# A change to a kernel

A Trainium2 kernel in raw Bass. Each change is traced through the code before it is run; then its result is given, and at the end why.

## The inputs

From the reference program:

~~~python
kernel_name = 'mk_cond_resid_d4_seqx_r4_c06ce8'
~~~

The reference program's inputs, by name, type and shape:

~~~text
x: float32 [32, 256, 256]
cond_1024: float32 [32, 256]
L0_cond_W_z: float32 [256, 256]
L0_cond_U_z: float32 [256, 256]
L0_cond_C_z: float32 [256, 256]
L0_cond_b_z: float32 [256]
L0_cond_W_r: float32 [256, 256]
L0_cond_U_r: float32 [256, 256]
L0_cond_C_r: float32 [256, 256]
L0_cond_b_r: float32 [256]
L0_cond_W: float32 [256, 256]
L0_cond_U: float32 [256, 256]
L0_cond_C: float32 [256, 256]
L0_cond_b: float32 [256]
L1_cond_W: float32 [256, 512]
L1_cond_b: float32 [256]
L1_cond_alpha: float32 [256]
L2_cond_W_f: float32 [256, 256]
L2_cond_b_f: float32 [256]
L2_cond_W_i: float32 [256, 256]
L2_cond_b_i: float32 [256]
L2_cond_W_h: float32 [256, 256]
L2_cond_b_h: float32 [256]
L3_cond_base_up: float32 [256, 256]
L3_cond_base_down: float32 [256, 256]
L3_cond_ln_gamma: float32 [256]
L3_cond_ln_beta: float32 [256]
L3_cond_W1: float32 [256, 256]
L3_cond_bias1: float32 [256]
L3_cond_W2: float32 [256, 8192]
L3_cond_bias2: float32 [8192]
~~~

## The kernel

This version passes the check below.

~~~python
import concourse.bass as bass
from concourse import mybir
from contextlib import ExitStack
B, T, D, R = 32, 256, 256, 8
P = 128
HALVES, SLABS, BLK = 2, 4, 32
SLAB = D // SLABS
SLOT = 4
BODY = 2 * SLOT
T_PAD = T + BODY
GB = 4
GROUPS = B // GB
COLS = 2 * T
EPS, LN_EPS = 1e-8, 1e-5
def build_program(nc, io):
    fp32, bf16 = mybir.dt.float32, mybir.dt.bfloat16
    ALU, ACT = mybir.AluOpType, mybir.ActivationFunctionType
    ctx = ExitStack()
    with ctx:
        def sb(name, shape, dt=fp32):
            return ctx.enter_context(nc.sbuf_tensor(name, shape, dt))
        def pb(name, shape):
            return ctx.enter_context(nc.psum_tensor(name, shape, fp32))
        def sem(name):
            return ctx.enter_context(nc.semaphore(name))
        wx = sb("wx", [P, HALVES, SLABS, 3, SLAB])
        cx = sb("cx", [P, HALVES, SLABS, 3, SLAB])
        urz = sb("urz", [P, HALVES, SLABS, 2, SLAB])
        uh = sb("uh", [P, HALVES, SLABS, SLAB])
        wz1 = sb("wz1", [P, HALVES, SLABS, SLAB])
        wh1 = sb("wh1", [P, HALVES, SLABS, SLAB])
        bias_rows = sb("bias_rows", [P, 4, SLAB])
        cond_f = sb("cond_f", [P, HALVES, B])
        leak = sb("leak", [P, HALVES, B])
        const_row = sb("const_row", [P, 4, SLAB])
        rest1 = sb("rest1", [P, 4, SLAB])
        rest2 = sb("rest2", [P, 4, SLAB])
        const_parts = [sb(f"const_part{n}", [P, 4, SLAB], bf16) for n in range(3)]
        ident = sb("ident", [P, P], bf16)
        x_in = sb("x_in", [P, 2, SLOT, HALVES, B])
        r_gate = sb("r_gate", [P, 2, SLAB])
        zero_z = sb("zero_z", [P, 2, SLAB, 2])
        cand_kept = sb("cand_kept", [P, 2, SLAB, 2])
        none_h = sb("none_h", [P, 2, SLAB, 2])
        h_f = sb("h_f", [P, 2, HALVES, B])
        x1_f = sb("x1_f", [P, 2, HALVES, B])
        rh = sb("rh", [P, 2, SLAB])
        rh_f = sb("rh_f", [P, 2, HALVES, B])
        zh = sb("zh", [P, 2, SLAB])
        gate = sb("gate", [P, 2, SLAB])
        gate_f = sb("gate_f", [P, 2, HALVES, B])
        gx = sb("gx", [P, 2, HALVES, B])
        leaked = sb("leaked", [P, 2, HALVES, B])
        pre1 = sb("pre1", [P, 2, HALVES, B])
        h1_f = sb("h1_f", [P, 2, HALVES, B])
        x2 = sb("x2", [P, HALVES, B, T])
        wl2 = sb("wl2", [P, HALVES, 3, HALVES, P])
        bl2 = sb("bl2", [P, 3, HALVES])
        wdown = sb("wdown", [P, HALVES, HALVES, P])
        wup = sb("wup", [P, HALVES, HALVES, P])
        w1 = sb("w1", [P, HALVES, HALVES, P])
        bias1 = sb("bias1", [P, HALVES])
        rank_rows = sb("rank_rows", [P, 4, 512])
        cond_rows = sb("cond_rows", [P, D])
        cond_slab = sb("cond_slab", [P, SLAB])
        gamma = sb("gamma", [P, SLAB])
        beta = sb("beta", [P, SLAB])
        stats = sb("stats", [P, 6])
        mean_var = sb("mean_var", [P, 2])
        var_eps = sb("var_eps", [P, 1])
        std = sb("std", [P, 1])
        rstd = sb("rstd", [P, 1])
        normed = sb("normed", [P, SLAB])
        scaled = sb("scaled", [P, SLAB])
        ada = sb("ada", [P, SLAB])
        ada_f = sb("ada_f", [P, HALVES, B])
        hid_f = sb("hid_f", [P, HALVES, B])
        rank_in = sb("rank_in", [P, 2, R, HALVES, B])
        arena = [sb(f"arena{n}", [P, 8 * COLS]) for n in range(4)]
        w2 = [space[:].rearrange("p (h j n) -> p h j n", h=HALVES, j=SLABS) for space in arena]
        pair = lambda space, at: space[:, 2 * at * COLS:2 * (at + 1) * COLS].rearrange("p (k c) -> p k c", k=2)
        f_t, i_t, c_t, rec = [pair(arena[0], n) for n in range(4)]
        ic, ni = [pair(arena[1], n) for n in range(2)]
        old = [w[:].rearrange("p a b c e -> p (a b c e)")[:, n * COLS:(n + 1) * COLS]
               for w, count in ((wx, 3), (cx, 3), (urz, 2)) for n in range(count)]
        old += [w[:].rearrange("p a b e -> p (a b e)") for w in (uh, wz1, wh1)]
        s_t, fn, fe, wrev, dec, wn, csum, hid2 = old[:8]
        rout_g = [old[8 + n].rearrange("p (w d) -> p w d", w=2) for n in range(2)]
        u_s, v_s = old[10][:, 0:T], old[10][:, T:2 * T]
        x3 = arena[2][:].rearrange("p (a h q t) -> p a h q t", a=2, h=HALVES, q=GB)
        rin_g = sb("rin_g", [P, 2, 2, HALVES, GB, BLK])
        mid = arena[1][:, 4 * COLS:8 * COLS].rearrange("p (q h t) -> p q h t", q=GB, h=HALVES)
        rank_out = arena[3][:].rearrange("p (w g d) -> p w g d", w=2, g=GROUPS)
        y = sb("y", [P, 2, HALVES, T])
        banks = [pb(f"bank{n}", [P, 512]) for n in range(8)]
        pre_a = banks[0:2]
        pre_g = banks[2:4]
        weights_in = sem("weights_in")
        adapter_in, tail_in = sem("adapter_in"), sem("tail_in")
        w2_in = [sem(f"w2_in{n}") for n in range(4)]
        ident_zero, ident_done = sem("ident_zero"), sem("ident_done")
        x_loaded = [sem("x_loaded0"), sem("x_loaded1")]
        const_pre, const_row_done, part_done, rest_done = (
            sem("const_pre"), sem("const_row_done"), sem("part_done"), sem("rest_done"))
        first_pre, first_z, first_cand = (
            sem("first_pre"), sem("first_z"), sem("first_cand"))
        zero_done = sem("zero_done")
        leak_done = sem("leak_done")
        rz_pre, cand_pre, gate_pre = sem("rz_pre"), sem("cand_pre"), sem("gate_pre")
        r_done, z_done, cand_done, gate_done, h1_done = sem("r_done"), sem("z_done"), sem("cand_done"), sem("gate_done"), sem("h1_done")
        rh_done, rhf_done, zh_done, kept_done = sem("rh_done"), sem("rhf_done"), sem("zh_done"), sem("kept_done")
        gatef_done, gx_done, pre1_done = sem("gatef_done"), sem("gx_done"), sem("pre1_done")
        h_done, hf_done, x1_done = sem("h_done"), sem("hf_done"), sem("x1_done")
        leaked_done, x2_done = sem("leaked_done"), sem("x2_done")
        ln_step, std_done, ada_done, hid_pre, hid_done = (
            sem("ln_step"), sem("std_done"), sem("ada_done"), sem("hid_pre"), sem("hid_done"))
        w2_used, rows_done, rin_done = (
            sem("w2_used"), sem("rows_done"), sem("rin_done"))
        scratch_out, rout_in = sem("scratch_out"), sem("rout_in")
        pad_done = sem("pad_done")
        l2_pre, f_done, i_done, c_done = sem("l2_pre"), sem("f_done"), sem("i_done"), sem("c_done")
        s_done, rec_done, fn_done, fe_done, ic_done, ni_done = (
            sem("s_done"), sem("rec_done"), sem("fn_done"), sem("fe_done"), sem("ic_done"), sem("ni_done"))
        wrev_done, wn_done, csum_done, dec_done, hid2_done, x3_done = (
            sem("wrev_done"), sem("wn_done"), sem("csum_done"), sem("dec_done"), sem("hid2_done"), sem("x3_done"))
        stage_done = sem("stage_done")
        u_pre, u_done, mid_pre, mid_done, v_pre, v_done, out_pre, y_done = (
            sem("u_pre"), sem("u_done"), sem("mid_pre"), sem("mid_done"), sem("v_pre"), sem("v_done"),
            sem("out_pre"), sem("y_done"))
        y_stored = [sem("y_stored0"), sem("y_stored1")]
        WEIGHT_LOADS = [(wx, "wx"), (cx, "cx"), (bias_rows, "bias_rows"), (cond_f, "cond_f"), (urz, "urz"),
                        (uh, "uh"), (wz1, "wz1"), (wh1, "wh1"), (leak, "alpha")]
        ADAPTER_LOADS = [(cond_rows, "cond_rows"), (cond_slab, "cond_slab"), (gamma, "gamma"), (beta, "beta"),
                         (w1, "w1"), (bias1, "bias1")]
        TAIL_LOADS = [(rank_rows, "bias2_rows"), (wl2, "wl2"), (bl2, "bl2"), (wdown, "wdown"), (wup, "wup")]
        TURNS = T // BODY
        BREAK = TURNS // 2
        STAGED = 6
        scratch = io["scratch"]
        block = ctx.enter_context(nc.Block())
        @block.sync
        def _(sp):
            for dst, name in WEIGHT_LOADS:
                sp.dma_start(dst[:], io[name]).then_inc(weights_in, 16)
            for s in range(2):
                sp.dma_start(x_in[:, s], io["x"][:, s * SLOT:(s + 1) * SLOT]).then_inc(x_loaded[s], 16)
            for dst, name in TAIL_LOADS:
                sp.dma_start(dst[:], io[name]).then_inc(tail_in, 16)
            for w in range(4):
                sp.dma_start(w2[w], io["w2"][:, w]).then_inc(w2_in[w], 16)
            with sp.Fori(0, TURNS) as n:
                for s in range(2):
                    sp.wait_ge(x1_done, n * BODY + (s + 1) * SLOT)
                    sp.dma_start(x_in[:, s], io["x"][:, bass.ds(n * BODY + BODY + s * SLOT, SLOT)]
                                 ).then_inc(x_loaded[s], 16)
            sp.wait_ge(rows_done, 4)
            for q in range(SLABS):
                for w in range(2):
                    sp.dma_start(scratch[w, :, 2 * q:2 * q + 2, :].rearrange("b r d -> b (r d)"),
                                 rank_rows[32 * q:32 * q + 32, 2 + w, :]).then_inc(scratch_out, 16)
            sp.wait_ge(scratch_out, 16 * 2 * SLABS)
            sp.wait_ge(pad_done, 2)
            for q in range(GB):
                for w in range(2):
                    sp.dma_start(rank_out[32 * q:32 * q + R, w],
                                 scratch[w].rearrange("(g q) r d -> q r g d", q=GB)[q]).then_inc(rout_in, 16)
            sp.sem_inc(y_stored[0], 1)
            sp.sem_inc(y_stored[1], 1)
            with sp.Fori(0, GROUPS) as g:
                for q in range(GB):
                    sp.wait_ge(y_done, g * GB + q + 2)
                    sp.dma_start(io["out"][:, :, bass.ds(g * GB + q, 1), :].rearrange("p h o t -> p h (o t)"),
                                 y[:, q % 2]).then_inc(y_stored[q % 2], 16)
            for s in range(2):
                sp.wait_ge(y_stored[s], 16 * B // 2 + 1)
        @block.gpsimd
        def _(pool):
            pool.memset(ident[:], 0.0).then_inc(ident_zero, 1)
            pool.wait_ge(ident_zero, 1)
            pool.affine_select(out=ident[:], in_=ident[:], compare_op=ALU.not_equal, fill=1.0, base=0,
                               pattern=[[-1, P]], channel_multiplier=1).then_inc(ident_done, 1)
            pool.memset(rin_g[:], 0.0).then_inc(pad_done, 1)
            pool.sem_inc(x2_done, 1)
            pool.sem_inc(y_done, 1)
            pool.wait_ge(leak_done, 1)
            pool.tensor_tensor(leaked[:, 0], leak[:], cond_f[:], ALU.mult).then_inc(leaked_done, 1)
            def turn(n):
                for u in range(BODY):
                    t = n * BODY + u
                    pool.wait_ge(h1_done, t + 2)
                    pool.tensor_tensor(leaked[:, (u + 1) % 2], leak[:], h1_f[:, u % 2],
                                       ALU.mult).then_inc(leaked_done, 1)
                    pool.tensor_tensor(x2[:, :, :, t], x1_f[:, u % 2], h1_f[:, u % 2],
                                       ALU.add).then_inc(x2_done, 1)
            with pool.Fori(0, BREAK) as n:
                turn(n)
            pool.wait_ge(w2_used, 4)
            pool.memset(rank_out, 0.0).then_inc(pad_done, 1)
            with pool.Fori(BREAK, TURNS) as n:
                turn(n)
            pool.wait_ge(pad_done, 2)
            def new_info(p, units):
                for unit in units:
                    k, c = unit % 2, p * 4 + unit
                    pool.wait_ge(c_done, c + 1)
                    pool.tensor_tensor(ic[:, k], i_t[:, k], c_t[:, k], ALU.mult).then_inc(ic_done, 1)
                    pool.wait_ge(rec_done, c + 1)
                    pool.wait_ge(ic_done, c + 1)
                    pool.tensor_tensor(ni[:, k], ic[:, k], rec[:, k], ALU.mult).then_inc(ni_done, 1)
            def factors(g, par):
                for w in range(2):
                    for half in range(HALVES):
                        pool.tensor_copy(rin_g[:, par, w, half, :, 0:R],
                                         rank_in[:, w, :, half, bass.ds(g * GB, GB)].rearrange("p r q -> p q r")
                                         ).then_inc(stage_done, 1)
                    pool.tensor_copy(rout_g[par][:, w, :], rank_out[:, w, bass.ds(g, 1), :]
                                     .rearrange("p o d -> p (o d)")).then_inc(stage_done, 1)
            def phase(p, par):
                new_info(p, range(2))
                pool.wait_ge(y_done, p * GB - GB + 1)
                factors(p, par)
                new_info(p, range(2, 4))
            new_info(0, range(4))
            pool.wait_ge(rin_done, 2)
            pool.wait_ge(rout_in, 16 * 2 * GB)
            factors(0, 0)
            new_info(1, range(2))
            factors(1, 1)
            new_info(1, range(2, 4))
            with pool.Fori(0, (GROUPS - 2) // 2) as n:
                phase(2 * n + 2, 0)
                phase(2 * n + 3, 1)
        @block.scalar
        def _(act):
            for dst, name in ADAPTER_LOADS:
                act.dma_start(dst[:], io[name]).then_inc(adapter_in, 16)
            act.wait_ge(ln_step, 3)
            act.activation(std[:], var_eps[:], ACT.Sqrt).then_inc(std_done, 1)
            act.wait_ge(hid_pre, 1)
            for m in range(HALVES):
                act.activation(hid_f[:, m], banks[4][:, m * B:(m + 1) * B], ACT.Gelu,
                               bias=bias1[:, m:m + 1]).then_inc(hid_done, 1)
            act.wait_ge(first_pre, 1)
            act.wait_ge(zero_done, 1)
            act.activation(zero_z[:, 0, :, 1], pre_a[0][:, SLAB:2 * SLAB], ACT.Sigmoid).then_inc(first_z, 1)
            act.activation(cand_kept[:, 0, :, 0], pre_a[0][:, 2 * SLAB:3 * SLAB], ACT.Tanh).then_inc(first_cand, 1)
            with act.Fori(0, TURNS) as n:
                for u in range(BODY):
                    t, now, nxt = n * BODY + u, u % 2, (u + 1) % 2
                    act.wait_ge(rz_pre, t + 1)
                    for half in range(HALVES):
                        e = slice(half * BLK, (half + 1) * BLK)
                        act.activation(r_gate[:, nxt, e], pre_a[nxt][:, e], ACT.Sigmoid).then_inc(r_done, 1)
                    act.activation(zero_z[:, nxt, :, 1], pre_a[nxt][:, SLAB:2 * SLAB],
                                   ACT.Sigmoid).then_inc(z_done, 1)
                    act.wait_ge(gate_pre, t + 1)
                    act.activation(gate[:, now], pre_g[now][:, 0:SLAB], ACT.Sigmoid).then_inc(gate_done, 1)
                    act.wait_ge(cand_pre, t + 1)
                    for half in range(HALVES):
                        e = slice(half * BLK, (half + 1) * BLK)
                        act.activation(cand_kept[:, nxt, e, 0],
                                       pre_a[nxt][:, 2 * SLAB + half * BLK:2 * SLAB + (half + 1) * BLK],
                                       ACT.Tanh).then_inc(cand_done, 1)
                    act.wait_ge(pre1_done, t + 1)
                    act.activation(h1_f[:, now], pre1[:, now], ACT.Tanh).then_inc(h1_done, 1)
            def gates(p, units, first=False):
                for unit in units:
                    k, c, m = unit % 2, p * 4 + unit, unit % 2
                    for mat, (dst, fun, done) in enumerate(
                            ((f_t, ACT.Sigmoid, f_done), (i_t, ACT.Sigmoid, i_done), (c_t, ACT.Identity, c_done))):
                        act.wait_ge(l2_pre, p * 12 + unit * 3 + mat + 1)
                        if mat == 0 and not (first and unit < 2):
                            act.wait_ge(fn_done, c - 1)
                            act.wait_ge(ic_done, c - 1)
                        act.activation(dst[:, k], banks[(unit * 3 + mat) % 4][:], fun,
                                       bias=bl2[:, mat, m:m + 1]).then_inc(done, 1)
            def hidden_layer(g):
                act.wait_ge(u_pre, g + 1)
                act.activation(u_s, banks[4][:, 0:T], ACT.Copy).then_inc(u_done, 1)
                for q in range(GB):
                    act.wait_ge(mid_pre, g * GB + q + 1)
                    act.activation(mid[:, q].rearrange("p h t -> p (h t)"), banks[5 + q % 3][:],
                                   ACT.Gelu).then_inc(mid_done, 1)
            def ranks_out(g):
                act.wait_ge(v_pre, g + 1)
                act.activation(v_s, banks[4][:, 0:T], ACT.Copy).then_inc(v_done, 1)
            gates(0, range(4), first=True)
            with act.Fori(0, GROUPS - 1) as n:
                gates(n + 1, range(2))
                hidden_layer(n)
                gates(n + 1, range(2, 3))
                ranks_out(n)
                gates(n + 1, range(3, 4))
            hidden_layer(GROUPS - 1)
            ranks_out(GROUPS - 1)
        @block.vector
        def _(dve):
            dve.wait_ge(adapter_in, 16 * len(ADAPTER_LOADS))
            dve.bn_stats(stats[:], cond_rows[:]).then_inc(ln_step, 1)
            dve.wait_ge(ln_step, 1)
            dve.bn_aggr(mean_var[:], stats[:]).then_inc(ln_step, 1)
            dve.wait_ge(ln_step, 2)
            dve.tensor_scalar(var_eps[:], mean_var[:, 1:2], LN_EPS, None, ALU.add).then_inc(ln_step, 1)
            dve.wait_ge(std_done, 1)
            dve.reciprocal(rstd[:], std[:]).then_inc(ln_step, 1)
            dve.wait_ge(ln_step, 4)
            dve.tensor_scalar(normed[:], cond_slab[:], mean_var[:, 0:1], rstd[:, 0:1],
                              ALU.subtract, ALU.mult).then_inc(ln_step, 1)
            dve.wait_ge(ln_step, 5)
            dve.tensor_tensor(scaled[:], normed[:], gamma[:], ALU.mult).then_inc(ln_step, 1)
            dve.wait_ge(ln_step, 6)
            dve.tensor_tensor(ada[:], scaled[:], beta[:], ALU.add).then_inc(ln_step, 1)
            dve.wait_ge(ln_step, 7)
            dve.transpose(ada_f[:].rearrange("p h b -> p (h b)"), ada[:]).then_inc(ada_done, 1)
            dve.wait_ge(weights_in, 16 * len(WEIGHT_LOADS))
            dve.memset(zero_z[:], 0.0).then_inc(zero_done, 1)
            dve.tensor_scalar(leak[:], leak[:], -1.0, 1.0, ALU.mult, ALU.add).then_inc(leak_done, 1)
            dve.tensor_copy(h1_f[:, 1], cond_f[:]).then_inc(h1_done, 1)
            dve.wait_ge(const_pre, 1)
            dve.tensor_tensor(const_row[:, 0:3].rearrange("p a e -> p (a e)"), pre_a[0][:, 0:192],
                              bias_rows[:, 0:3].rearrange("p a e -> p (a e)"), ALU.add).then_inc(const_row_done, 1)
            dve.tensor_copy(const_row[:, 3], bias_rows[:, 3]).then_inc(const_row_done, 1)
            dve.wait_ge(const_row_done, 2)
            dve.tensor_copy(const_parts[0][:], const_row[:]).then_inc(part_done, 1)
            dve.wait_ge(part_done, 1)
            dve.tensor_tensor(rest1[:], const_row[:], const_parts[0][:], ALU.subtract).then_inc(rest_done, 1)
            dve.wait_ge(rest_done, 1)
            dve.tensor_copy(const_parts[1][:], rest1[:]).then_inc(part_done, 1)
            dve.wait_ge(part_done, 2)
            dve.tensor_tensor(rest2[:], rest1[:], const_parts[1][:], ALU.subtract).then_inc(rest_done, 1)
            dve.wait_ge(rest_done, 2)
            dve.tensor_copy(const_parts[2][:], rest2[:]).then_inc(part_done, 1)
            dve.wait_ge(first_cand, 1)
            dve.tensor_tensor(none_h[:, 0, :, 1], zero_z[:, 0, :, 1], cand_kept[:, 0, :, 0],
                              ALU.mult).then_inc(h_done, 1)
            dve.wait_ge(h_done, 1)
            dve.transpose(h_f[:, 0].rearrange("p h b -> p (h b)"), none_h[:, 0, :, 1]).then_inc(hf_done, 2)
            dve.wait_ge(x_loaded[0], 16)
            dve.wait_ge(hf_done, 2)
            dve.tensor_tensor(x1_f[:, 0], x_in[:, 0, 0], h_f[:, 0], ALU.add).then_inc(x1_done, 1)
            def turn(n):
                for u in range(BODY):
                    t, now, nxt = n * BODY + u, u % 2, (u + 1) % 2
                    slot, at = ((u + 1) // SLOT) % 2, (u + 1) % SLOT
                    for half in range(HALVES):
                        e = slice(half * BLK, (half + 1) * BLK)
                        dve.wait_ge(r_done, 2 * t + half + 1)
                        dve.tensor_tensor(rh[:, nxt, e], r_gate[:, nxt, e], none_h[:, now, e, 1],
                                          ALU.mult).then_inc(rh_done, 1)
                    for half in range(HALVES):
                        dve.wait_ge(rh_done, 2 * t + half + 1)
                        dve.transpose(rh_f[:, nxt, half], rh[:, nxt, half * BLK:(half + 1) * BLK]
                                      ).then_inc(rhf_done, 1)
                    dve.wait_ge(z_done, t + 1)
                    dve.tensor_tensor(zh[:, nxt], zero_z[:, nxt, :, 1], none_h[:, now, :, 1],
                                      ALU.mult).then_inc(zh_done, 1)
                    dve.wait_ge(zh_done, t + 1)
                    dve.tensor_tensor(cand_kept[:, nxt, :, 1], none_h[:, now, :, 1], zh[:, nxt],
                                      ALU.subtract).then_inc(kept_done, 1)
                    dve.wait_ge(gate_done, t + 1)
                    dve.transpose(gate_f[:, now].rearrange("p h b -> p (h b)"), gate[:, now]).then_inc(gatef_done, 1)
                    dve.wait_ge(gatef_done, t + 1)
                    dve.tensor_tensor(gx[:, now], gate_f[:, now], x1_f[:, now], ALU.mult).then_inc(gx_done, 1)
                    dve.wait_ge(kept_done, t + 1)
                    for half in range(HALVES):
                        e = slice(half * BLK, (half + 1) * BLK)
                        dve.wait_ge(cand_done, 2 * t + half + 1)
                        dve.tensor_tensor_scan(none_h[:, nxt, e].rearrange("p e a -> p (e a)"),
                                               zero_z[:, nxt, e].rearrange("p e a -> p (e a)"),
                                               cand_kept[:, nxt, e].rearrange("p e a -> p (e a)"),
                                               0.0, ALU.mult, ALU.add).then_inc(h_done, 1)
                    for half in range(HALVES):
                        dve.wait_ge(h_done, 2 * t + half + 2)
                        dve.transpose(h_f[:, nxt, half], none_h[:, nxt, half * BLK:(half + 1) * BLK, 1]
                                      ).then_inc(hf_done, 1)
                    dve.wait_ge(gx_done, t + 1)
                    dve.wait_ge(leaked_done, t + 1)
                    dve.tensor_tensor(pre1[:, now], gx[:, now], leaked[:, now], ALU.add).then_inc(pre1_done, 1)
                    if at == 0:
                        dve.wait_ge(x_loaded[slot], (n + 1 + (1 if slot == 0 else 0)) * 16)
                    dve.wait_ge(x2_done, t + 1)
                    dve.wait_ge(hf_done, 2 * t + 4)
                    dve.tensor_tensor(x1_f[:, nxt], x_in[:, slot, at], h_f[:, nxt], ALU.add).then_inc(x1_done, 1)
            with dve.Fori(0, BREAK) as n:
                turn(n)
            dve.wait_ge(tail_in, 16 * len(TAIL_LOADS))
            for w in range(4):
                dve.wait_ge(w2_used, w + 1)
                dve.tensor_tensor(rank_rows[:, w], banks[4 + w][:], rank_rows[:, w], ALU.add).then_inc(rows_done, 1)
            for w in range(2):
                dve.wait_ge(rows_done, w + 1)
                dve.transpose(rank_in[:, w].rearrange("p r h b -> p (r h b)"), rank_rows[:, w]).then_inc(rin_done, 1)
            with dve.Fori(BREAK, TURNS) as n:
                turn(n)
            def scan_unit(p, unit, par):
                k, c, m, hf = unit % 2, p * 4 + unit, unit % 2, unit // 2
                dve.wait_ge(i_done, c + 1)
                dve.scalar_tensor_tensor(s_t, f_t[:, k], EPS, i_t[:, k], ALU.add, ALU.add).then_inc(s_done, 1)
                dve.wait_ge(s_done, c + 1)
                dve.reciprocal(rec[:, k], s_t).then_inc(rec_done, 1)
                dve.wait_ge(rec_done, c + 1)
                dve.tensor_tensor(fn, f_t[:, k], rec[:, k], ALU.mult).then_inc(fn_done, 1)
                dve.wait_ge(fn_done, c + 1)
                dve.tensor_scalar(fe, fn, EPS, None, ALU.add).then_inc(fe_done, 1)
                dve.wait_ge(fe_done, c + 1)
                for b in range(2):
                    rev = slice(b * T, (b + 1) * T)
                    dve.tensor_tensor_scan(wrev[:, rev][:, ::-1], fe[:, rev][:, ::-1], fe[:, rev][:, ::-1],
                                           1.0, ALU.mult, ALU.bypass).then_inc(wrev_done, 1)
                for b in range(2):
                    col = slice(b * T, (b + 1) * T)
                    dve.tensor_tensor_scan(dec[:, col], fe[:, col], fe[:, col],
                                           cond_f[:, m, bass.ds(p * GB + 2 * hf + b, 1)],
                                           ALU.mult, ALU.bypass).then_inc(dec_done, 1)
                dve.wait_ge(wrev_done, 2 * c + 2)
                dve.wait_ge(ni_done, c + 1)
                dve.tensor_tensor(wn, wrev, ni[:, k], ALU.mult).then_inc(wn_done, 1)
                dve.wait_ge(wn_done, c + 1)
                for b in range(2):
                    col = slice(b * T, (b + 1) * T)
                    dve.tensor_tensor_scan(csum[:, col], wn[:, col], wn[:, col],
                                           0.0, ALU.add, ALU.bypass).then_inc(csum_done, 1)
                dve.wait_ge(csum_done, 2 * c + 2)
                dve.wait_ge(dec_done, 2 * c + 2)
                dve.tensor_tensor(hid2, csum, dec, ALU.add).then_inc(hid2_done, 1)
                dve.wait_ge(hid2_done, c + 1)
                dve.tensor_tensor(x3[:, par, m, 2 * hf:2 * hf + 2, :].rearrange("p q t -> p (q t)"),
                                  x2[:, m, bass.ds(p * GB + 2 * hf, 2), :].rearrange("p q t -> p (q t)"),
                                  hid2, ALU.add).then_inc(x3_done, 1)
            def outputs(g, qs, par):
                for q in qs:
                    dve.wait_ge(out_pre, g * GB + q + 1)
                    dve.wait_ge(y_stored[q % 2], (g * 2 + q // 2) * 16 + 1)
                    dve.scalar_tensor_tensor(y[:, q % 2], x3[:, par, :, q, :], 2.0,
                                             banks[5 + (GB + q) % 3][:].rearrange("p (h t) -> p h t", h=HALVES),
                                             ALU.mult, ALU.add).then_inc(y_done, 1)
            def phase(p, par):
                for unit in range(3):
                    scan_unit(p, unit, par)
                outputs(p - 1, range(2), 1 - par)
                scan_unit(p, 3, par)
                outputs(p - 1, range(2, 4), 1 - par)
            for unit in range(4):
                scan_unit(0, unit, 0)
            with dve.Fori(0, (GROUPS - 2) // 2) as n:
                phase(2 * n + 1, 1)
                phase(2 * n + 2, 0)
            phase(GROUPS - 1, 1)
            outputs(GROUPS - 1, range(GB), 1)
        @block.tensor
        def _(pe):
            def tiles(out, lo, n, stationary, moving, start=False, ready=None):
                for k in range(HALVES):
                    if ready:
                        ready(k)
                    for j in range(SLABS):
                        mm = pe.matmul(out[32 * j:32 * j + 32, lo:lo + n], stationary[:, k, :], moving(k, j),
                                       start=start and k == 0, stop=k == 1, tile_position=(0, 32 * j),
                                       skip_group_check=True)
                return mm
            def constants(out, lo, n):
                for part in range(3):
                    mm = pe.matmul(out[:, 0:n], ident[:],
                                   const_parts[part][:].rearrange("p a e -> p (a e)")[:, lo:lo + n],
                                   start=part == 0, stop=False, skip_group_check=True)
                return mm
            flat3 = lambda w: (lambda k, j: w[:, k, j].rearrange("p a e -> p (a e)"))
            flat1 = lambda w: (lambda k, j: w[:, k, j])
            pe.wait_ge(adapter_in, 16 * len(ADAPTER_LOADS))
            pe.wait_ge(ada_done, 1)
            for m in range(HALVES):
                for k in range(HALVES):
                    mm = pe.matmul(banks[4][:, m * B:(m + 1) * B], w1[:, k, m], ada_f[:, k],
                                   start=k == 0, stop=k == 1)
            mm.then_inc(hid_pre, 1)
            pe.wait_ge(weights_in, 16 * len(WEIGHT_LOADS))
            tiles(pre_a[0], 0, 3 * SLAB, cond_f, flat3(cx), start=True).then_inc(const_pre, 1)
            pe.wait_ge(part_done, 3)
            pe.wait_ge(ident_done, 1)
            pe.wait_ge(x_loaded[0], 16)
            constants(pre_a[0], 0, 3 * SLAB)
            tiles(pre_a[0], 0, 3 * SLAB, x_in[:, 0, 0], flat3(wx)).then_inc(first_pre, 1)
            def turn(n):
                for u in range(BODY):
                    t, now, nxt = n * BODY + u, u % 2, (u + 1) % 2
                    slot, at = ((u + 1) // SLOT) % 2, (u + 1) % SLOT
                    if at == 0:
                        pe.wait_ge(x_loaded[slot], (n + 1 + (1 if slot == 0 else 0)) * 16)
                    constants(pre_a[nxt], 0, 3 * SLAB)
                    tiles(pre_a[nxt], 0, 3 * SLAB, x_in[:, slot, at], flat3(wx))
                    tiles(pre_a[nxt], 0, 2 * SLAB, h_f[:, now], flat3(urz),
                          ready=lambda k: pe.wait_ge(hf_done, 2 * t + k + 1)).then_inc(rz_pre, 1)
                    constants(pre_g[now], 3 * SLAB, SLAB)
                    pe.wait_ge(x1_done, t + 1)
                    tiles(pre_g[now], 0, SLAB, x1_f[:, now], flat1(wz1))
                    pe.wait_ge(h1_done, t + 1)
                    tiles(pre_g[now], 0, SLAB, h1_f[:, nxt], flat1(wh1)).then_inc(gate_pre, 1)
                    pe.wait_ge(z_done, t + 1)
                    tiles(pre_a[nxt], 2 * SLAB, SLAB, rh_f[:, nxt], flat1(uh),
                          ready=lambda k: pe.wait_ge(rhf_done, 2 * t + k + 1)).then_inc(cand_pre, 1)
            with pe.Fori(0, BREAK) as n:
                turn(n)
            pe.wait_ge(hid_done, 2)
            for w in range(4):
                pe.wait_ge(w2_in[w], 16)
                for k in range(HALVES):
                    for j in range(SLABS):
                        mm = pe.matmul(banks[4 + w][32 * j:32 * j + 32, :], hid_f[:, k], w2[w][:, k, j],
                                       start=k == 0, stop=k == 1, tile_position=(0, 32 * j))
                mm.then_inc(w2_used, 1)
            with pe.Fori(BREAK, TURNS) as n:
                turn(n)
            def gate_products(p, unit, first=False):
                m, hf = unit % 2, unit // 2
                for mat in range(3):
                    at = unit * 3 + mat
                    if at >= 4 or not first:
                        prev = at - 4 if at >= 4 else at + 8
                        unit_before = (p if at >= 4 else p - 1) * 4 + prev // 3
                        pe.wait_ge((f_done, i_done, c_done)[prev % 3], unit_before + 1)
                    for k in range(HALVES):
                        mm = pe.matmul(banks[at % 4][:], wl2[:, k, mat, m],
                                       x2[:, k, bass.ds(p * GB + 2 * hf, 2), :].rearrange("p q t -> p (q t)"),
                                       start=k == 0, stop=k == 1)
                    mm.then_inc(l2_pre, 1)
            def rank_products(par, w, moving, done):
                for k in range(HALVES):
                    for q in range(GB):
                        mm = pe.matmul(banks[4][32 * q:32 * q + 32, 0:T], rin_g[:, par, w, k, q], moving(k, q),
                                       start=k == 0, stop=k == 1, tile_position=(0, 32 * q))
                mm.then_inc(done, 1)
            def dense(par, q, bank, weights, moving, w, low):
                for m in range(HALVES):
                    for k in range(HALVES):
                        pe.matmul(banks[bank][:, m * T:(m + 1) * T], weights[:, k, m], moving(k, q),
                                  start=k == 0, stop=False, skip_group_check=True)
                    mm = pe.matmul(banks[bank][:, m * T:(m + 1) * T],
                                   rout_g[par][32 * q:32 * q + R, w, m * P:(m + 1) * P],
                                   low[32 * q:32 * q + R, :], start=False, stop=True,
                                   tile_position=(32 * q, 0), skip_group_check=True)
                return mm
            def down(g, par):
                pe.wait_ge(x3_done, g * 4 + 4)
                pe.wait_ge(stage_done, g * STAGED + STAGED)
                rank_products(par, 0, lambda k, q: x3[:, par, k, q], u_pre)
                pe.wait_ge(y_done, g * GB + 1)
                pe.wait_ge(u_done, g + 1)
                for q in range(GB):
                    if q == 3:
                        pe.wait_ge(mid_done, g * GB + 1)
                    dense(par, q, 5 + q % 3, wdown, lambda k, q: x3[:, par, k, q], 1, u_s).then_inc(mid_pre, 1)
            def up_ranks(g, par):
                pe.wait_ge(mid_done, g * GB + GB)
                rank_products(par, 1, lambda k, q: mid[:, q, k], v_pre)
            def up(g, par, qs):
                pe.wait_ge(v_done, g + 1)
                for q in qs:
                    if q == 3:
                        pe.wait_ge(y_done, g * GB + 2)
                    dense(par, q, 5 + (GB + q) % 3, wup, lambda k, q: mid[:, q, k], 0, v_s).then_inc(out_pre, 1)
            def phase(p, par):
                gate_products(p, 0)
                gate_products(p, 1)
                down(p - 1, 1 - par)
                gate_products(p, 2)
                up_ranks(p - 1, 1 - par)
                up(p - 1, 1 - par, range(2))
                gate_products(p, 3)
                up(p - 1, 1 - par, range(2, GB))
            pe.wait_ge(x2_done, T + 1)
            pe.wait_ge(cand_done, 2 * T)
            pe.wait_ge(gate_done, T)
            pe.wait_ge(tail_in, 16 * len(TAIL_LOADS))
            for unit in range(4):
                gate_products(0, unit, first=True)
            with pe.Fori(0, (GROUPS - 2) // 2) as n:
                phase(2 * n + 1, 1)
                phase(2 * n + 2, 0)
            phase(GROUPS - 1, 1)
            down(GROUPS - 1, 1)
            up_ranks(GROUPS - 1, 1)
            up(GROUPS - 1, 1, range(GB))
def _rows(w):
    n = w.shape[1]
    return w.reshape(SLABS, HALVES, BLK, n).transpose(0, 2, 1, 3).reshape(P, HALVES, n)
def _cols(w):
    s = w.shape[:-1]
    w = w.reshape(*s, SLABS, HALVES, BLK)
    n = len(s)
    return w.transpose(*range(n), n + 1, n, n + 2).reshape(*s, HALVES, P)
def _slabs(np, ws):
    return np.stack([_rows(w).reshape(P, HALVES, SLABS, SLAB) for w in ws], axis=3)
def _part(v):
    return v.reshape(SLABS, HALVES, BLK).transpose(0, 2, 1).reshape(P, HALVES)
def _by_slab(v):
    s = v.shape[:-2]
    n = len(s)
    v = v.reshape(*s, SLABS, HALVES, BLK, R)
    return v.transpose(*range(n), n, n + 3, n + 1, n + 2).reshape(*s, SLABS, 512)
def _by_rank(v):
    s = v.shape[:-2]
    v = _cols(v.swapaxes(-1, -2))
    return v.reshape(*s, SLABS, 512)
def kernel(**inputs):
    import numpy as np
    import concourse.bacc as bacc
    from concourse.bass_utils import run_bass_kernel_spmd
    a = {k: np.asarray(v) for k, v in inputs.items()}
    cond = a["cond_1024"]
    slab_rows = lambda v: np.repeat(v.reshape(SLABS, 1, SLAB), B, axis=1).reshape(P, SLAB)
    x = a["x"].reshape(B, T, SLABS, HALVES, BLK).transpose(2, 4, 1, 3, 0).reshape(P, T, HALVES, B)
    x_pad = np.zeros((P, T_PAD, HALVES, B), x.dtype)
    x_pad[:, :T] = x
    w2 = _rows(a["L3_cond_W2"]).reshape(P, HALVES, 4, D, R)
    factors = lambda v: np.stack([_by_slab(v[..., 2, :, :]), _by_slab(v[..., 1, :, :]),
                                  _by_rank(v[..., 0, :, :]), _by_rank(v[..., 3, :, :])], axis=-3)
    w2 = factors(w2).transpose(0, 2, 1, 3, 4)
    bias2 = factors(a["L3_cond_bias2"].reshape(4, D, R))
    host = {
        "x": x_pad,
        "wx": _slabs(np, [a["L0_cond_W_r"], a["L0_cond_W_z"], a["L0_cond_W"]]),
        "cx": _slabs(np, [a["L0_cond_C_r"], a["L0_cond_C_z"], a["L0_cond_C"]]),
        "urz": _slabs(np, [a["L0_cond_U_r"], a["L0_cond_U_z"]]),
        "uh": _slabs(np, [a["L0_cond_U"]])[:, :, :, 0],
        "wz1": _slabs(np, [a["L1_cond_W"][:, D:].T])[:, :, :, 0],
        "wh1": _slabs(np, [a["L1_cond_W"][:, :D].T])[:, :, :, 0],
        "bias_rows": np.stack([slab_rows(a[k]) for k in ("L0_cond_b_r", "L0_cond_b_z", "L0_cond_b", "L1_cond_b")],
                              axis=1),
        "cond_f": _rows(cond.T),
        "alpha": np.repeat(_part(a["L1_cond_alpha"])[:, :, None], B, axis=2),
        "wl2": np.stack([_cols(_rows(a[k].T)) for k in ("L2_cond_W_f", "L2_cond_W_i", "L2_cond_W_h")], axis=2),
        "bl2": np.stack([_part(a[k]) for k in ("L2_cond_b_f", "L2_cond_b_i", "L2_cond_b_h")], axis=1),
        "wdown": _cols(_rows(a["L3_cond_base_down"])),
        "wup": _cols(_rows(a["L3_cond_base_up"].T)),
        "w1": _cols(_rows(a["L3_cond_W1"])),
        "bias1": _part(a["L3_cond_bias1"]),
        "w2": w2,
        "bias2_rows": np.repeat(bias2.transpose(1, 0, 2)[:, None], B, axis=1).reshape(P, 4, 512),
        "cond_rows": np.concatenate([cond] * SLABS, axis=0),
        "cond_slab": cond.reshape(B, SLABS, SLAB).transpose(1, 0, 2).reshape(P, SLAB),
        "gamma": slab_rows(a["L3_cond_ln_gamma"]),
        "beta": slab_rows(a["L3_cond_ln_beta"]),
    }
    nc = bacc.Bacc("TRN2", target_bir_lowering=False, num_devices=1)
    arrays, io = {}, {}
    for name, v in host.items():
        v = np.ascontiguousarray(v)
        arrays[f"in_{name}"] = v
        io[name] = nc.dram_tensor(f"in_{name}", v.shape, mybir.dt.from_np(v.dtype), kind="ExternalInput").ap()
    io["scratch"] = nc.dram_tensor("scratch", (2, B, R, D), mybir.dt.float32, kind="Internal").ap()
    io["out"] = nc.dram_tensor("out_0", (P, HALVES, B, T), mybir.dt.float32, kind="ExternalOutput").ap()
    build_program(nc, io)
    r = run_bass_kernel_spmd(nc, [arrays], core_ids=[0])
    y = r.results[0]["out_0"]
    return y.reshape(SLABS, BLK, HALVES, B, T).transpose(3, 4, 0, 2, 1).reshape(B, T, D)
~~~

## The check

Each version is built for the chip and then run in the instruction-level simulator with its race detector on. The run must end, and the outputs must be finite and agree with the reference within bounds. A version can fail by a data race, a semaphore race, a deadlock, NaN or inf, wrong values, a read of memory that it has not written, or a refusal by the build. The simulator fills memory that was never written with NaN and refuses most reads of bytes that still belong to an earlier tile.

## Change 1, to the kernel above

~~~diff
--- before.py
+++ after.py
@@ -36,7 +36,8 @@
         rest1 = sb("rest1", [P, 4, SLAB])
         rest2 = sb("rest2", [P, 4, SLAB])
         const_parts = [sb(f"const_part{n}", [P, 4, SLAB], bf16) for n in range(3)]
-        ident = sb("ident", [P, P], bf16)
+        const_stack = sb("const_stack", [3 * B, SLABS, 4 * SLAB], bf16)
+        ident = sb("ident", [3 * B, B], bf16)
         x_in = sb("x_in", [P, 2, SLOT, HALVES, B])
         r_gate = sb("r_gate", [P, 2, SLAB])
         zero_z = sb("zero_z", [P, 2, SLAB, 2])
@@ -95,10 +96,10 @@
         banks = [pb(f"bank{n}", [P, 512]) for n in range(8)]
         pre_a = banks[0:2]
         pre_g = banks[2:4]
-        weights_in = sem("weights_in")
+        first_in, wx_in, weights_in = sem("first_in"), sem("wx_in"), sem("weights_in")
         adapter_in, tail_in = sem("adapter_in"), sem("tail_in")
         w2_in = [sem(f"w2_in{n}") for n in range(4)]
-        ident_zero, ident_done = sem("ident_zero"), sem("ident_done")
+        ident_zero, ident_done, stack_done = sem("ident_zero"), sem("ident_done"), sem("stack_done")
         x_loaded = [sem("x_loaded0"), sem("x_loaded1")]
         const_pre, const_row_done, part_done, rest_done = (
             sem("const_pre"), sem("const_row_done"), sem("part_done"), sem("rest_done"))
@@ -128,8 +129,8 @@
             sem("u_pre"), sem("u_done"), sem("mid_pre"), sem("mid_done"), sem("v_pre"), sem("v_done"),
             sem("out_pre"), sem("y_done"))
         y_stored = [sem("y_stored0"), sem("y_stored1")]
-        WEIGHT_LOADS = [(wx, "wx"), (cx, "cx"), (bias_rows, "bias_rows"), (cond_f, "cond_f"), (urz, "urz"),
-                        (uh, "uh"), (wz1, "wz1"), (wh1, "wh1"), (leak, "alpha")]
+        FIRST_LOADS = [(cond_f, "cond_f"), (cx, "cx"), (bias_rows, "bias_rows"), (leak, "alpha")]
+        WEIGHT_LOADS = [(urz, "urz"), (uh, "uh"), (wz1, "wz1"), (wh1, "wh1")]
         ADAPTER_LOADS = [(cond_rows, "cond_rows"), (cond_slab, "cond_slab"), (gamma, "gamma"), (beta, "beta"),
                          (w1, "w1"), (bias1, "bias1")]
         TAIL_LOADS = [(rank_rows, "bias2_rows"), (wl2, "wl2"), (bl2, "bl2"), (wdown, "wdown"), (wup, "wup")]
@@ -140,10 +141,13 @@
         block = ctx.enter_context(nc.Block())
         @block.sync
         def _(sp):
+            for dst, name in FIRST_LOADS:
+                sp.dma_start(dst[:], io[name]).then_inc(first_in, 16)
+            sp.dma_start(wx[:], io["wx"]).then_inc(wx_in, 16)
+            for s in range(2):
+                sp.dma_start(x_in[:, s], io["x"][:, s * SLOT:(s + 1) * SLOT]).then_inc(x_loaded[s], 16)
             for dst, name in WEIGHT_LOADS:
                 sp.dma_start(dst[:], io[name]).then_inc(weights_in, 16)
-            for s in range(2):
-                sp.dma_start(x_in[:, s], io["x"][:, s * SLOT:(s + 1) * SLOT]).then_inc(x_loaded[s], 16)
             for dst, name in TAIL_LOADS:
                 sp.dma_start(dst[:], io[name]).then_inc(tail_in, 16)
             for w in range(4):
@@ -177,8 +181,11 @@
         def _(pool):
             pool.memset(ident[:], 0.0).then_inc(ident_zero, 1)
             pool.wait_ge(ident_zero, 1)
-            pool.affine_select(out=ident[:], in_=ident[:], compare_op=ALU.not_equal, fill=1.0, base=0,
-                               pattern=[[-1, P]], channel_multiplier=1).then_inc(ident_done, 1)
+            for part in range(3):
+                eye = ident[part * B:(part + 1) * B, :]
+                pool.affine_select(out=eye, in_=eye, compare_op=ALU.not_equal, fill=1.0, base=0,
+                                   pattern=[[-1, B]], channel_multiplier=1).then_inc(ident_done, 1)
+            pool.wait_ge(ident_done, 3)
             pool.memset(rin_g[:], 0.0).then_inc(pad_done, 1)
             pool.sem_inc(x2_done, 1)
             pool.sem_inc(y_done, 1)
@@ -240,6 +247,11 @@
             for m in range(HALVES):
                 act.activation(hid_f[:, m], banks[4][:, m * B:(m + 1) * B], ACT.Gelu,
                                bias=bias1[:, m:m + 1]).then_inc(hid_done, 1)
+            act.wait_ge(part_done, 1)
+            for j in range(SLABS):
+                act.activation(const_stack[0:B, j, :],
+                               const_parts[0][j * B:(j + 1) * B].rearrange("p a e -> p (a e)"),
+                               ACT.Copy).then_inc(stack_done, 1)
             act.wait_ge(first_pre, 1)
             act.wait_ge(zero_done, 1)
             act.activation(zero_z[:, 0, :, 1], pre_a[0][:, SLAB:2 * SLAB], ACT.Sigmoid).then_inc(first_z, 1)
@@ -312,7 +324,7 @@
             dve.tensor_tensor(ada[:], scaled[:], beta[:], ALU.add).then_inc(ln_step, 1)
             dve.wait_ge(ln_step, 7)
             dve.transpose(ada_f[:].rearrange("p h b -> p (h b)"), ada[:]).then_inc(ada_done, 1)
-            dve.wait_ge(weights_in, 16 * len(WEIGHT_LOADS))
+            dve.wait_ge(first_in, 16 * len(FIRST_LOADS))
             dve.memset(zero_z[:], 0.0).then_inc(zero_done, 1)
             dve.tensor_scalar(leak[:], leak[:], -1.0, 1.0, ALU.mult, ALU.add).then_inc(leak_done, 1)
             dve.tensor_copy(h1_f[:, 1], cond_f[:]).then_inc(h1_done, 1)
@@ -330,6 +342,12 @@
             dve.tensor_tensor(rest2[:], rest1[:], const_parts[1][:], ALU.subtract).then_inc(rest_done, 1)
             dve.wait_ge(rest_done, 2)
             dve.tensor_copy(const_parts[2][:], rest2[:]).then_inc(part_done, 1)
+            dve.wait_ge(part_done, 3)
+            for part in (1, 2):
+                for j in range(SLABS):
+                    dve.tensor_copy(const_stack[part * B:(part + 1) * B, j, :],
+                                    const_parts[part][j * B:(j + 1) * B].rearrange("p a e -> p (a e)")
+                                    ).then_inc(stack_done, 1)
             dve.wait_ge(first_cand, 1)
             dve.tensor_tensor(none_h[:, 0, :, 1], zero_z[:, 0, :, 1], cand_kept[:, 0, :, 0],
                               ALU.mult).then_inc(h_done, 1)
@@ -459,10 +477,9 @@
                                        skip_group_check=True)
                 return mm
             def constants(out, lo, n):
-                for part in range(3):
-                    mm = pe.matmul(out[:, 0:n], ident[:],
-                                   const_parts[part][:].rearrange("p a e -> p (a e)")[:, lo:lo + n],
-                                   start=part == 0, stop=False, skip_group_check=True)
+                for j in range(SLABS):
+                    mm = pe.matmul(out[32 * j:32 * j + 32, 0:n], ident[:], const_stack[:, j, lo:lo + n],
+                                   start=True, stop=False, tile_position=(0, 32 * j), skip_group_check=True)
                 return mm
             flat3 = lambda w: (lambda k, j: w[:, k, j].rearrange("p a e -> p (a e)"))
             flat1 = lambda w: (lambda k, j: w[:, k, j])
@@ -473,13 +490,15 @@
                     mm = pe.matmul(banks[4][:, m * B:(m + 1) * B], w1[:, k, m], ada_f[:, k],
                                    start=k == 0, stop=k == 1)
             mm.then_inc(hid_pre, 1)
-            pe.wait_ge(weights_in, 16 * len(WEIGHT_LOADS))
+            pe.wait_ge(first_in, 16 * len(FIRST_LOADS))
             tiles(pre_a[0], 0, 3 * SLAB, cond_f, flat3(cx), start=True).then_inc(const_pre, 1)
-            pe.wait_ge(part_done, 3)
-            pe.wait_ge(ident_done, 1)
+            pe.wait_ge(ident_done, 3)
+            pe.wait_ge(stack_done, 3 * SLABS)
             pe.wait_ge(x_loaded[0], 16)
+            pe.wait_ge(wx_in, 16)
             constants(pre_a[0], 0, 3 * SLAB)
             tiles(pre_a[0], 0, 3 * SLAB, x_in[:, 0, 0], flat3(wx)).then_inc(first_pre, 1)
+            pe.wait_ge(weights_in, 16 * len(WEIGHT_LOADS))
             def turn(n):
                 for u in range(BODY):
                     t, now, nxt = n * BODY + u, u % 2, (u + 1) % 2
~~~

### Trace

1. The diff, hunk by hunk.
- Adds `const_stack` [96, 4, 256] bf16; `ident` shrinks from [128,128] to [96,32].
- New semaphores `first_in`, `wx_in`, `stack_done`.
- Loads split into FIRST_LOADS (cond_f, cx, bias_rows, leak), `wx` alone, and WEIGHT_LOADS (urz, uh, wz1, wh1).
- Sync issues first loads, wx, x slots, then weights.
- Pool builds three 32×32 eyes, `ident_done` +1 each, and waits for 3.
- Act copies part 0 into `const_stack[0:32, j]` after `part_done` 1.
- DVE waits on `first_in` instead of `weights_in`.
- DVE copies parts 1 and 2 into `const_stack[32:96]` after `part_done` 3.
- `constants` becomes four column-tile matmuls, each `start=True`.
- PE waits change: `first_in`, `ident_done` 3, `stack_done` 12, `wx_in`; `weights_in` moves to just before the turns.

2. Space. `const_stack` adds 4·256·2 = 2048 bytes per partition; `ident` drops from 256 to 64 bytes; growth is 1856 bytes. Old total in bytes: wx, cx 6144 each, urz 4096, uh/wz1/wh1 2048 each: 22528. bias_rows, const_row, rest1, rest2 4096; cond_f, leak 512; const_parts 1536; ident 256; x_in 2048: 8448. zero_z, cand_kept, none_h 3072; twelve 512-byte buffers (r_gate, h_f, x1_f, rh, rh_f, zh, gate, gate_f, gx, leaked, pre1, h1_f) 6144. x2 65536. wl2 6144, bl2 24, wdown/wup/w1 6144, bias1 8, rank_rows 8192, cond_rows 1024: 21536. cond_slab, gamma, beta, normed, scaled, ada, ada_f, hid_f 2048, statistics 44. rank_in 4096, arenas 65536, rin_g 4096, y 4096. Sum: 207180. New sum: 209036. The Trainium skill, "SBUF — State Buffer", gives about 208 KiB usable, 212992 bytes. The margin is near 3900 bytes, and padding about 60 tensors to 32 bytes costs only a few hundred since most sizes are multiples already. It fits. Three more semaphores on roughly 80 stay below the 256 on the core, of which some are reserved.

3. DMA counts. `first_in` receives 4×16 = 64 and both waiters ask `16 * len(FIRST_LOADS)` = 64, the full total. `wx_in` is one DMA, waited at 16. `weights_in` receives 64 and PE waits for 64. No wait sits on a partial count, so no different set of increments can meet it.

4. Who reads each load? DVE after `first_in`: `leak` in place, `cond_f` into `h1_f[:, 1]`, `bias_rows`, all FIRST_LOADS. PE after `first_in`: `cond_f`, `cx`. Pool reads `leak` and `cond_f` after `leak_done`, which DVE raises after its `first_in` wait. `wx` is first read in `tiles(..., flat3(wx))`, behind `pe.wait_ge(wx_in, 16)`. urz, uh, wz1, wh1 are read in PE's `turn`, behind the moved `weights_in` wait.

5. DVE lost its `weights_in` wait. Does it touch those tensors later through `old`? `dec`, `hid2`, `rout_g`, `u_s` alias cx, urz, uh, wz1, wh1. DVE's scan writes follow `i_done`, which follows `l2_pre` from PE, issued after PE's `weights_in` wait and all turns. Pool's `factors(0, 0)` follows `new_info(0, …)` and `c_done`; Act's `u_s` follows `u_pre`. Each chain passes through PE after the wait, so the DMA writes are ordered first.

6. The eyes. `memset` covers all 96 partitions and `ident_zero` gates the three selects, which touch disjoint partitions 0-31, 32-63, 64-95. Is the channel index counted from the slice start? If it is, p − c = 0 puts 1.0 on each diagonal. If it were the absolute partition, slices 1 and 2 would give 32+p−c and 64+p−c, > 0 everywhere, and stay zero; the Trainium skill does not say for this instruction. In that case only part 0, the bf16 rounding of `const_row`, would reach PSUM: finite values with relative error near 2⁻⁹ on the constant term. The worst reading is a small precision loss, with no NaN. The pool's own `wait_ge(ident_done, 3)` is met by its three increments.

7. `part_done` waits. Increments 1, 2, 3 come from DVE copies, each separated by waits on DVE (`part_done` 1, `rest_done` 1, `part_done` 2, `rest_done` 2). Value 1 can only mean `const_parts[0]` written, so `act.wait_ge(part_done, 1)` is unambiguous. Act's read of `const_parts[0]` runs beside DVE's read in `rest1`; both read SBUF. `dve.wait_ge(part_done, 3)` covers the same-engine read of part 2.

8. Coverage of `const_stack`. Act writes rows 0-31 for j = 0..3, DVE rows 32-63 and 64-95 for j = 0..3; each copy is [32, 256] to [32, 256]. All 12 blocks are written once, disjoint. `stack_done` gets 4 + 8 = 12 increments from two engines, and the only wait is for 12, the total.

9. Legality of the copies. Sources start at 0, 32, 64, 96 and destinations at 0, 32 or 64, all quadrant starts, 32 partitions, one input each. The start-partition refusal in the Trainium skill, "VectorE: DVE Perf Modes", concerns the SBUF inputs of two-input instructions, and its held rule includes outputs with their own start quadrant, so a shifted single-input copy is within the model. For ScalarE the Trainium skill does not say; this is the least supported operand. Dtype is bf16 to bf16, exact.

10. Deadlock? Act reaches the new wait after `hid_pre` and its Gelu. `part_done` 1 needs `const_pre` from PE, which follows `hid_pre` and `first_in` only. PE then waits `stack_done` 12: Act's copies precede its `first_pre` wait, DVE's precede `first_cand`. Neither depends on `first_pre`, so the chain is acyclic.

11. The new matmul. Stationary [96, 32], moving [96, n], both bf16 from partition 0; output partitions 32j..32j+31 with `tile_position=(0, 32 * j)` matches the operand starts. out[32j+b, c] = Σ_part const_parts[part][32j+b, lo+c], the same sum as before. For `pre_a`: lo 0, n 192; for `pre_g`: lo 192, n 64, end 256, in bounds.

12. PSUM bits. The Trainium skill, "PSUM — Partial Sum Buffer", states that a start clears the bank only on the quadrants written. j = 0 clears quadrant 0, j = 3 quadrant 3; no start erases another's bits. All four quadrants are overwritten on columns 0..n, and the following `tiles` with start false accumulate there. All share row position 0 and differ by column tile, which may share a bank.

13. Overwrite of bank 0 against DVE's read for `const_row`. The removed `part_done` 3 wait closed this. Now `stack_done` 12 includes DVE copies issued after `part_done` 3, hence after `const_row_done` 2. In the turns, the waits before `constants` are unchanged and it writes the same partitions and columns: at t = 0 bank 1 is fresh; at later t, `hf_done`/`h1_done` waits of step t−1 follow Act's reads of step t−2.

14. Forecast. No race, cycle or unwritten read was found. The riskiest new access is PE's read of `const_stack` and overwrite of `pre_a[0]`, closed by `pe.wait_ge(stack_done, 3 * SLABS)`. Residual risks are a build refusal of the partition-shifted ScalarE copy or the 96-row tile, then the eye indexing of step 6. A pass is expected.

Verdict before the run: it passes the check (chance of passing: 77 in 100).

### Result

The version passed the check.

## Why change 1 passed

A near version failed with a data race:

~~~text
RaceCondition: Serialization hazard (Pool instruction with Q7 core 0 writing SBUF partitions 32-47 then Pool instruction with Q7 core 2 writing SBUF partitions 32-47): the earlier instruction is Pool instruction #8 and engine Pool is only synchronized with Pool instructions through #5 when the current instruction issues; two Q7 cores both reading, or both writing, the same 16 SBUF partitions at the same time can corrupt data and hang the Pool engine (seen on trn2 hardware). Make the Pool engine wait for the earlier instruction's completion before it issues the current one.
Earlier instruction:
[cut]
~~~

From that version to this one:

~~~diff
--- before.py
+++ after.py
@@ -186,4 +186,5 @@
                 pool.affine_select(out=eye, in_=eye, compare_op=ALU.not_equal, fill=1.0, base=0,
                                    pattern=[[-1, B]], channel_multiplier=1).then_inc(ident_done, 1)
+            pool.wait_ge(ident_done, 3)
             pool.memset(rin_g[:], 0.0).then_inc(pad_done, 1)
             pool.sem_inc(x2_done, 1)
~~~

The weakest place is the Pool queue, between the new `affine_select` loop and `pool.memset(rin_g[:], 0.0)`. The eyes now start at partitions 0, 32 and 64. In a Pool compute instruction the Q7 cores are counted from the operand's start partition, so core 0 writes partitions 32-47 of `ident[32:64]`, while core 2 writes partitions 32-47 in the memset of `rin_g`, which starts at 0. The message states the deciding rule: two Q7 cores both writing, or both reading, the same 16 partitions at once can corrupt data and hang the engine, so the later instruction must wait for the earlier one's completion. The Trainium skill, "GPSIMD Engine Reference", adds that consecutive Pool instructions are no barrier between cores.

`pool.wait_ge(ident_done, 3)` supplies that wait, and it is the only line the near version lacks. There the message names core 0 and then core 2 on partitions 32-47, which fits the second eye as instruction #8 and the memset, the first Pool instruction after the eyes and one that starts at partition 0, as the later one. The memory is different (`ident` against `rin_g`); two different cores writing the same partitions, with no wait between, are enough to raise the hazard. The kernel before the change needed no such wait because its single select started at partition 0, so each core kept the same partitions in both instructions.

The trace in hindsight. The pass was forecast without the real risk. Step 14 named PE's read of `const_stack` as riskiest; step 6 checked `pool.wait_ge(ident_done, 3)` only for being met, and never set the eyes beside the `rin_g` memset. Steps 3, 8, 10, 12 and 13 carried the forecast, and step 2's sums recount to 207180 and 209036.

Step 5 is true but incomplete: the four names it quotes alias cx, urz, uh/wz1 and wh1 as stated. It leaves out that `old[0:3]` are wx, so `s_t`, `fn` and `fe` alias wx; the ordering holds there too, since PE waits on `wx_in` before its turns.

Steps 6 and 9 rested on guesses. The build accepted the shifted copies and the 96-row tile; the message supports counting cores from the slice start. Chip behaviour: not run.

To carry over. When a change gives a Pool instruction an operand that starts at a partition other than 0, map Q7 cores to partitions for it and for its neighbours on the Pool queue. Where different cores both write or both read the same 16 partitions, check for a wait on the earlier instruction's completion, even if the tensors differ.
